# A change to a kernel

A Trainium2 kernel in raw Bass. Each change is traced through the code before it is run; then its result is given, and at the end why.

## The inputs

From the reference program:

~~~python
kernel_name = 'mk_adaln_d2_jaxref_r8_25f4c0'
~~~

The reference program's inputs, by name, type and shape:

~~~text
L0_attn_x: float32 [4, 512, 256]
L0_attn_wq: float32 [256, 256]
L0_attn_bq: float32 [256]
L0_attn_wk: float32 [256, 256]
L0_attn_bk: float32 [256]
L0_attn_wv: float32 [256, 256]
L0_attn_bv: float32 [256]
L0_attn_wo: float32 [256, 256]
L0_attn_bo: float32 [256]
L0_ffn_gate_w: float32 [256, 8]
L0_ffn_w_gate: float32 [8, 256, 176]
L0_ffn_w_up: float32 [8, 256, 176]
L0_ffn_w_down: float32 [8, 176, 256]
L0_ffn_sw_gate: float32 [256, 352]
L0_ffn_sw_up: float32 [256, 352]
L0_ffn_sw_down: float32 [352, 256]
L0_c: float32 [4, 256]
L0_wmod: float32 [256, 1536]
L1_attn_w_q: float32 [256, 2048]
L1_attn_w_kv: float32 [256, 1024]
L1_attn_w_dense: float32 [2048, 256]
L1_ffn_gate_w: float32 [32, 256]
L1_ffn_w1: float32 [32, 128, 256]
L1_ffn_w2: float32 [32, 256, 128]
L1_ffn_w3: float32 [32, 128, 256]
L1_ffn_sw1: float32 [256, 256]
L1_ffn_sw2: float32 [256, 256]
L1_ffn_sw3: float32 [256, 256]
L1_c: float32 [4, 256]
L1_wmod: float32 [256, 1536]
~~~

## The kernel

This version passes the check below. Parts that the changes do not touch are left out, as marked.

~~~python
from contextlib import ExitStack
import numpy as np
import concourse.bass as bass
from concourse import mybir
ALU = mybir.AluOpType
ACT = mybir.ActivationFunctionType
AX = mybir.AxisListType
F32 = mybir.dt.float32
F32R = mybir.dt.float32r
I32 = mybir.dt.int32
U32 = mybir.dt.uint32
P = 128
B, S, D = 4, 512, 256
KT = D // P
TT = S // P
# ... lines 16 to 18 left out
H0, HD0 = 16, 16
GROUP0 = 4
HALF0 = H0 // 4
# ... lines 22 to 27 left out
ROW = D + 2
# ... lines 29 to 32 left out
        self.sem, self.n = sem, 0
    def up(self, by=1):
        self.n += by
        return self.sem, self.n
class Banks:
    def __init__(self, first, n):
        self.first, self.n, self.turn = first, n, 0
        self.free = {first + i: None for i in range(n)}
        self.had = {}
    def next(self):
        for _ in range(self.n):
            bank = self.first + self.turn % self.n
            self.turn += 1
            if bank not in self.had or self.free[bank] is not self.had[bank]:
                self.had[bank] = self.free[bank]
                return bank
        raise AssertionError("no bank is free at this step")
class Kernel:
    def __init__(self, nc, ins, out, stack):
        self.nc, self.ins, self.out, self.stack = nc, ins, out, stack
        self.pe, self.dve, self.act, self.pool, self.sp = nc.tensor, nc.vector, nc.scalar, nc.gpsimd, nc.sync
        self.psum = stack.enter_context(nc.psum_tensor("psum", [P, 8, 512], F32))
# ... lines 55 to 58 left out
        self.mod = [self.sb(stack, f"mod{l}", [P, 12, B]) for l in range(2)]
# ... lines 60 to 63 left out
        self.eps = self.sb(stack, "eps", [P, 1])
        self.c = self.sb(stack, "c", [P, 2, KT, B])
        self.silu_c = self.sb(stack, "silu_c", [P, 2, KT, B])
# ... lines 67 to 74 stand in the diff
            self.fills += [(l, a, min(10, n - a)) for a in range(0, n, 10)]
            self.slots.append(nc.dram_tensor(f"slots{l}", (slot_tiles(n_exp, picked) * P, ROW), F32).ap())
            self.results.append(nc.dram_tensor(f"results{l}", (NT * P * picked, D), F32).ap())
    def sb(self, stack, name, shape, dtype=F32):
        return stack.enter_context(self.nc.sbuf_tensor(name, shape, dtype))
    def sem(self, name):
        if name not in self.counts:
            self.counts[name] = Count(self.stack.enter_context(self.nc.semaphore(name)))
        return self.counts[name]
# ... lines 84 to 94 left out
def begin(k):
    sp, act, pool, ins = k.sp, k.act, k.pool, k.ins
    x_in = ins["x"].rearrange("b (t p) d -> p (b t) d", p=P)
    first, ident = k.sem("dma_x0"), k.sem("dma_ident")
    act.dma_start(k.x[:, 0:TT, :], x_in[:, 0:TT, :]).then_inc(first.sem, 16)
    x0 = first.up(16)
    act.dma_start(k.ident[:, :], ins["ident"]).then_inc(ident.sem, 16)
# ... lines 102 to 112 left out
def load_rest_of_x(k):
    sp, rest = k.sp, k.sem("dma_x")
    x_in = k.ins["x"].rearrange("b (t p) d -> p (b t) d", p=P)
    for b in range(1, B):
        tiles = slice(b * TT, (b + 1) * TT)
        sp.dma_start(k.x[:, tiles, :], x_in[:, tiles, :]).then_inc(rest.sem, 16)
        rest.up(16)
    for t in range(TT, NT):
        k.x_ready[t] = (rest.sem, rest.n)
def fill_slots(k, j, after):
    sp = k.sp
    l, lo, n = k.fills[j]
    fill = k.sem(f"dma_fill{l}")
    if j == 0:
        sp.wait_ge(*k.empty_ready)
    sp.wait_ge(*after)
# ... lines 129 to 164 stand in the diff
        vec.up()
        dve.tensor_scalar(sign, g, 0.0, 2.0, ALU.is_ge, ALU.mult).then_inc(vec.sem, 1)
        dve.wait_ge(*vec.up())
        dve.tensor_tensor(mag, g, neg, ALU.max).then_inc(vec.sem, 1)
        dve.wait_ge(*vec.up())
# ... lines 170 to 177 stand in the diff
        self.xn = k.sb(stack, f"xn_{tag}", [P, n_xn, D])
        self.h32 = k.sb(stack, f"h32_{tag}", [P, n_32, KT, S])
        if n_split:
            self.hh = k.sb(stack, f"h_hi_{tag}", [P, n_split, KT, S], F32R)
# ... lines 182 to 188 stand in the diff
        self.split_free = [None] * max(n_split, 1)
        self.n_xn, self.xn_of = 0, {}
    def vector_stats(self, tiles):
        k, dve, s = self.k, self.k.dve, self.s_stat
        if self.s_xn.n:
            dve.wait_ge(self.s_xn.sem, self.s_xn.n)
        for i, tile in enumerate(tiles):
            if i == 0 or k.x_ready[tile] != k.x_ready[tiles[i - 1]]:
                dve.wait_ge(*k.x_ready[tile])
            dve.bn_stats(k.stats[:, i, :], k.x[:, tile, :]).then_inc(s.sem, 1)
            s.up()
        dve.wait_ge(s.sem, s.n)
        for i in range(len(tiles)):
            dve.bn_aggr(k.mv[:, i, :], k.stats[:, i, :]).then_inc(s.sem, 1)
            s.up()
        self.n = len(tiles)
        self.stats = s.sem, s.n
    def scalar_sd(self):
        k, act = self.k, self.k.act
        act.wait_ge(*k.eps_ready)
        act.wait_ge(*self.stats)
        act.activation(k.lnw[:, 0, 0:self.n], k.mv[:, 0:self.n, 1], ACT.Sqrt,
                       bias=k.eps[:, 0:1]).then_inc(self.s_sd.sem, 1)
        self.sd = self.s_sd.up()
    def vector_rstd(self):
        k, dve, s, n = self.k, self.k.dve, self.s_rstd, self.n
        var = k.mv[:, 0:n, 1]
        sd, r, a, c, rstd = (k.lnw[:, i, 0:n] for i in range(5))
        dve.wait_ge(*self.sd)
        dve.reciprocal(r, sd).then_inc(s.sem, 1)
        dve.wait_ge(*s.up())
        dve.scalar_tensor_tensor(a, var, LN_EPS, r, ALU.add, ALU.mult).then_inc(s.sem, 1)
        dve.wait_ge(*s.up())
        dve.tensor_tensor(c, a, r, ALU.mult).then_inc(s.sem, 1)
        dve.wait_ge(*s.up())
        dve.tensor_scalar(a, c, -0.5, 1.5, ALU.mult, ALU.add).then_inc(s.sem, 1)
        dve.wait_ge(*s.up())
        dve.tensor_tensor(rstd, a, r, ALU.mult).then_inc(s.sem, 1)
        dve.wait_ge(*s.up())
    def vector_xn(self, b, t, at):
# ... lines 229 to 232 left out
        dve.tensor_scalar(self.xn[:, n, :], k.x[:, b * TT + t, :], k.mv[:, at, 0:1], k.lnw[:, 4, at:at + 1],
                          ALU.subtract, ALU.mult).then_inc(self.s_xn.sem, 1)
        self.xn_of[b, t] = n, self.s_xn.up()
    def tensor_turn(self, b, t, banks):
        k, pe = self.k, self.k.pe
        if t == 0:
            self.banks[b] = [banks.next() for _ in range(KT)]
            for bank in self.banks[b]:
                if banks.free[bank]:
                    pe.wait_ge(*banks.free[bank])
        n, ready = self.xn_of[b, t]
        pe.wait_ge(*ready)
        for i in range(KT):
            mm = pe.transpose(k.psum[:, self.banks[b][i], t * P:(t + 1) * P], self.xn[:, n, i * P:(i + 1) * P],
                              k.ident[:, :])
        mm.then_inc(self.s_xT.sem, 1)
        self.xn_free[n] = self.turned[b] = self.s_xT.up()
    def vector_h(self, b, banks, free=None):
# ... lines 251 to 262 stand in the diff
        if self.split_free[slot]:
            act.wait_ge(*self.split_free[slot])
        for i in range(KT):
            act.wait_ge(*self.h_ready[b, i])
            act.activation(self.hh[:, slot, i, :], self.h32[:, b % self.n_32, i, :],
                           ACT.Copy).then_inc(self.s_hi.sem, 1)
            self.h_ready[b, i, "hi"] = self.s_hi.up()
    def gpsimd_lo(self, b):
        k, pool, slot = self.k, self.k.pool, b % self.n_split
        for i in range(KT):
            pool.wait_ge(*self.h_ready[b, i, "hi"])
            pool.tensor_tensor(self.hl[:, slot, i, :], self.h32[:, b % self.n_32, i, :], self.hh[:, slot, i, :],
                               ALU.subtract).then_inc(self.s_lo.sem, 1)
            self.split_ready[b] = self.s_lo.up()
    def split(self, b, i, cols=slice(0, S)):
        return self.hh[:, b % self.n_split, i, cols], self.hl[:, b % self.n_split, i, cols]
def tensor_residual(k, yT, half, bank, ready):
    pe, done = k.pe, k.sem("pe_yT")
# ... lines 281 to 286 left out
    mm.then_inc(done.sem, 1)
    return done.up()
def vector_residual(k, b, half, bank, ready):
    dve, done = k.dve, k.sem("dve_x")
    lo = b * TT + half * (TT // 2)
    xs = k.x[:, lo:lo + TT // 2, :].rearrange("p t d -> p (t d)")
    dve.wait_ge(*ready)
    dve.tensor_tensor(xs, xs, k.psum[:, bank, :], ALU.add).then_inc(done.sem, 1)
# ... lines 295 to 298 left out
def attention0(k):
    ins, psum = k.ins, k.psum
    pe, dve, act, pool, sp = k.pe, k.dve, k.act, k.pool, k.sp
    with ExitStack() as st:
        sb = lambda name, shape, dt=F32: k.sb(st, "a0_" + name, shape, dt)
        NH, NET, NW = 3, 3, 3 * D
# ... lines 305 to 307 left out
        stk = sb("stk", [P, 2, NH, HALF0, S], F32R)
        v = sb("v", [P, B, TT, H0, 32])
        nmax = sb("nmax", [P, 2, TT, GROUP0])
        ncol = sb("ncol", [P, 2, TT, P], F32R)
        nrow = sb("nrow", [8, 2, S], F32R)
        et = sb("et", [P, NET, GROUP0, S])
# ... lines 314 to 316 left out
        norm = Norm(k, early, "a0", 0, 0, 2, 1, n_xn=TT)
        w_hi, w_lo = eb("w_hi", [P, KT * NW], F32R), eb("w_lo", [P, KT * NW], F32R)
        rope, bias = eb("rope", [P, 3, S]), eb("bias", [P, 4])
        qk = eb("qk", [P, 2, 4, S], F32R)
# ... lines 321 to 324 left out
        s_small, s_const = k.sem("dma_small"), k.sem("pool_a0_const")
# ... lines 326 to 328 left out
        s_to, s_stk = [k.sem(f"dma_qk{i}") for i in range(2)], [k.sem(f"dma_stk{i}") for i in range(NH)]
        s_s, s_max, s_ncol, s_nT, s_nrow = k.sem("pe_s"), k.sem("dve_max"), k.sem("pool_ncol"), k.sem("pe_nT"), k.sem("act_nrow")
        s_nmax = [k.sem(f"dma_nmax{i}") for i in range(2)]
        s_sT, s_e, s_pv = k.sem("pe_sT"), k.sem("act_e"), k.sem("pe_pv")
        s_cT, s_rinv, s_ctxn, s_ctx = k.sem("dve_cT"), k.sem("dve_rinv"), k.sem("pool_ctx"), k.sem("dve_ctx")
        s_ctxhi, s_ctxlo = k.sem("act_ctx_hi"), k.sem("pool_ctx_lo")
# ... lines 335 to 341 stand in the diff
        stage_in = {}
        def stage(j):
            at = KT * 6 * D + j * S
            return flat[:, at:at + S]
        def w(i, a, z):
            return w_hi[:, i * NW + a:i * NW + z], w_lo[:, i * NW + a:i * NW + z]
        def sync_stage(j):
            src, hi, lo, c = staged[j]
            one = k.sem(f"dma_stage{j}")
            sp.dma_start(stage(j), src[:, c * S:(c + 1) * S]).then_inc(one.sem, 16)
            stage_in[j] = one.up(16)
        def scalar_stage(j):
            src, hi, lo, c = staged[j]
            act.wait_ge(*stage_in[j])
            act.activation(hi[:, c * S:(c + 1) * S], stage(j), ACT.Copy).then_inc(s_whi.sem, 1)
            stage_in[j, "hi"] = s_whi.up()
        def gpsimd_stage(j):
            src, hi, lo, c = staged[j]
            pool.wait_ge(*stage_in[j, "hi"])
# ... lines 361 to 373 stand in the diff
        sp.dma_start(bias[:, :], ins["b0_qk"]).then_inc(s_small.sem, 16)
        s_small.up(16)
        sp.dma_start(bo[:, :], ins["b0_o"]).then_inc(s_small.sem, 16)
# ... lines 377 to 402 stand in the diff
            pe.wait_ge(*small)
            for j in (n_w, n_w + 1):
                pe.wait_ge(*stage_in[j])
            if g.free[bank]:
                pe.wait_ge(*g.free[bank])
            for m in range(KT):
                for gr in range(GROUP0):
                    c = (gr % 2) * D + m * P
                    mm = pe.matmul(psum[:, bank, m:m + 1], stage(n_w + gr // 2)[:, c:c + P], bvp[:, gr:gr + 1],
# ... lines 412 to 414 left out
        def vector_bias(bank, ready):
            dve.wait_ge(*ready)
            dve.tensor_tensor(bo[:, :], bo[:, :], psum[:, bank, 0:KT], ALU.add).then_inc(s_ot.sem, 1)
            g.free[bank] = s_ot.up()
        qk_bank, qk_done, v_done, v_bank, v_ready = {}, {}, {}, {}, {}
        work_free, qk_free = [None] * 2, [None] * 2
        o_ready, e_ready, hi_ready, lo_ready, written = {}, {}, {}, {}, {}
        def tensor_qk(b, i, odd):
# ... lines 423 to 425 left out
            pe.wait_ge(*norm.split_ready[b])
            if (b, i, odd) == (0, 0, 0):
                pe.wait_ge(*w_ready)
            col = (2 * i + odd) * P
            for kt in range(KT):
                mm = k.mm3(psum[:, n, :], w(kt, col, col + P), norm.split(b, kt), kt == 0, kt == KT - 1)
            mm.then_inc(s_qk.sem, 1)
            qk_done[b, i, odd] = s_qk.up()
        def scalar_rope(b, i):
            n = qk_bank[b, i, 1]
            if work_free[i]:
# ... lines 437 to 443 stand in the diff
            g.free[n] = o_ready[b, i] = s_ropeO.up()
        def vector_rope(b, i):
            n = qk_bank[b, i, 0]
            if work_free[i]:
# ... lines 448 to 454 stand in the diff
            g.free[n] = s_ropeE.up()
            dve.wait_ge(*o_ready[b, i])
            dve.tensor_tensor(turned[:, i, 2, :], turned[:, i, 1, :], rope[:, 2, :], ALU.mult).then_inc(s_ropeE.sem, 1)
            dve.wait_ge(*s_ropeE.up())
            dve.tensor_tensor(turned[:, i, 2, :], turned[:, i, 0, :], turned[:, i, 2, :],
                              ALU.add).then_inc(s_ropeE.sem, 1)
            e_ready[b, i] = s_ropeE.up()
        def scalar_halves(b, i):
            if qk_free[i]:
                act.wait_ge(*qk_free[i])
            act.wait_ge(*o_ready[b, i])
            act.activation(qk[:, i, 2, :], turned[:, i, 1, :], ACT.Copy).then_inc(s_qkhi.sem, 1)
            hi_ready[b, i, 1] = s_qkhi.up()
            act.wait_ge(*e_ready[b, i])
            act.activation(qk[:, i, 0, :], turned[:, i, 2, :], ACT.Copy).then_inc(s_qkhi.sem, 1)
            hi_ready[b, i, 0] = s_qkhi.up()
        def gpsimd_halves(b, i):
            for odd in (1, 0):
                pool.wait_ge(*hi_ready[b, i, odd])
                pool.tensor_tensor(qk[:, i, 2 * odd + 1, :], turned[:, i, 2 - odd, :], qk[:, i, 2 * odd, :],
                                   ALU.subtract).then_inc(s_qklo.sem, 1)
# ... lines 476 to 487 stand in the diff
                pe.wait_ge(*g.free[n])
            for j in range(2):
                t = 2 * pair + j
                for kt in range(KT):
                    mm = k.mm3(psum[:, n, j * D:(j + 1) * D], norm.split(b, kt, slice(t * P, (t + 1) * P)),
                               w(kt, 2 * D, 3 * D), kt == 0, kt == KT - 1)
            mm.then_inc(s_v.sem, 1)
            v_done[b, pair] = s_v.up()
# ... lines 496 to 503 stand in the diff
            g.free[n] = v_ready[b] = s_vc.up()
# ... lines 505 to 540 stand in the diff
            n = 2 * (u % 2)
            if r == 0 and G >= 2:
                dve.wait_ge(*ncol_ready[G - 2])
            dve.wait_ge(*s_done[u])
            dve.tensor_reduce(nmax[:, G % 2, qt, 2 * p:2 * p + 2], psum[:, n:n + 2, :], AX.X, ALU.max,
                              negate=True).then_inc(s_max.sem, 1)
            max_done[u] = s_max.up()
        def gpsimd_ncol(G):
            pairs = ncol[:, G % 2, :, 0:2 * GROUP0].rearrange("p t (h x) -> p t h x", x=2)
            hi, lo = pairs[:, :, :, 0], pairs[:, :, :, 1]
            if G == 0:
                pool.wait_ge(*ncol_zero)
# ... lines 553 to 555 left out
            pool.tensor_copy(hi, nmax[:, G % 2]).then_inc(s_ncol.sem, 1)
            pool.wait_ge(*s_ncol.up())
            pool.tensor_tensor(lo, nmax[:, G % 2], hi, ALU.subtract).then_inc(s_ncol.sem, 1)
# ... lines 559 to 577 left out
        def gpsimd_nmax(G):
            pool.wait_ge(*nrow_ready[G])
            for p in range(2):
                pair = of(G, p)
# ... lines 582 to 587 left out
        def tensor_turned(G, r, hh):
            kt, p = divmod(r, 2)
            u = 2 * (8 * G + r) + hh
            if u >= 2:
                pe.wait_ge(*e_done[u - 2])
            else:
                pe.wait_ge(*g.free[4 + hh])
            if r == 0:
                pe.wait_ge(*nmax_in[G])
            if u == 0:
                pe.wait_ge(*ones_in)
            pair, rows = of(G, p), slice(64 * hh, 64 * hh + 50)
            pe.matmul(psum[:, 4 + hh, :], pair[rows, 1, kt * P:(kt + 1) * P], pair[rows, 0, :], start=True,
                      stop=True).then_inc(s_sT.sem, 1)
            sT_done[u] = s_sT.up()
            if G % 2 and r == 7:
                stk_free[G // 2] = sT_done[u]
        def scalar_exp(G, r, hh):
            kt, p = divmod(r, 2)
            u, n = 2 * (8 * G + r) + hh, TT * G + kt
            if u == 0:
                act.wait_ge(*stage_in[len(staged) - 1, "lo"])
                act.wait_ge(*lo_ready[B - 1, 1])
            if n >= NET and p == 0 and hh == 0:
                act.wait_ge(*pv_done[n - NET])
# ... lines 613 to 622 stand in the diff
                    pe.wait_ge(*g.free[6])
# ... lines 624 to 631 stand in the diff
        cT_done, rinv_done, ctxn_done, ctx_done, ctxhi_done, ctx_ready = ({} for _ in range(6))
        ctx_free = [None] * GROUP0
        blocks = cT[:, :].rearrange("p (c i) -> p c i", i=32)
        def vector_sums(G):
            if G:
                dve.wait_ge(*ctx_done[G - 1])
            else:
                dve.wait_ge(*written[B - 1, 0])
                dve.wait_ge(*written[B - 1, 1])
# ... lines 641 to 646 left out
            dve.reciprocal(rinv[:, :, :], blocks[:, :, HD0:HD0 + 1]).then_inc(s_rinv.sem, 1)
            rinv_done[G] = s_rinv.up()
        def gpsimd_normalise(G):
            pool.wait_ge(*rinv_done[G])
            pool.tensor_tensor(blocks[:, :, 0:HD0], blocks[:, :, 0:HD0],
                               rinv[:, :, :].broadcast_to([P, TT * 4, HD0]), ALU.mult).then_inc(s_ctxn.sem, 1)
# ... lines 653 to 659 left out
        def scalar_ctx(G):
            gr = G % GROUP0
# ... lines 662 to 666 left out
        def gpsimd_ctx(G):
            gr = G % GROUP0
            pool.wait_ge(*ctxhi_done[G])
            pool.tensor_tensor(ctx[:, 1, gr, :], ctx32[:, :], ctx[:, 0, gr, :], ALU.subtract).then_inc(s_ctxlo.sem, 1)
# ... lines 671 to 673 left out
        def tensor_out(b, m):
# ... lines 675 to 677 left out
            if (b, m) == (0, 0):
                pe.wait_ge(*stage_in[len(staged) - 1, "lo"])
            pe.wait_ge(*ctx_ready[GROUP0 * b + GROUP0 - 1])
# ... lines 681 to 688 left out
        def vector_out(b, m):
# ... lines 690 to 692 left out
            dve.tensor_scalar(oT[:, m, :], psum[:, o_bank[b, m], :], bo[:, m:m + 1], k.gate[0][:, 0, m, b:b + 1],
                              ALU.add, ALU.mult).then_inc(s_ot.sem, 1)
            late.free[o_bank[b, m]] = ot_done[b] = s_ot.up()
        def tensor_back(b, half):
            y_bank[b, half] = n = late.next()
            if late.free[n]:
                pe.wait_ge(*late.free[n])
# ... lines 700 to 706 stand in the diff
                        tensor_qk(b - 1, i, odd)
            if b < B:
                for t in range(TT):
                    norm.tensor_turn(b, t, g)
        def early_tensor_v(b):
            if b:
# ... lines 713 to 723 stand in the diff
            if b == 1:
                vector_bias(*bias_at)
# ... lines 726 to 738 stand in the diff
                for i in range(2):
                    scalar_halves(b - 1, i)
                for half in range(2):
                    scalar_v(b - 1, half)
            if b < B:
                norm.scalar_hi(b)
            if b == 1:
                for j in range(n_w, len(staged)):
                    scalar_stage(j)
        def early_gpsimd(b):
            if b:
                for i in range(2):
# ... lines 751 to 759 stand in the diff
        def early_sync(b):
            if b:
                for i in range(2):
# ... lines 763 to 774 left out
        NG = B * H0 // GROUP0
        PER_BATCH = 8 * H0 // GROUP0
        NCOL_AT, NT_AT, EXP_AT, PV_AT, CTX_AT = 8, 9, 13, 16, 23
        OUT_AT, BACK_AT = (53, 55), (59, 61)
        late = Banks(7, 1)
        late.free[7] = g.free[7]
        def groups(s, at, n=1, every=1):
            for G in range(NG):
                r, rest = divmod(s - 8 * G - at, every)
# ... lines 784 to 797 stand in the diff
                d = s - PER_BATCH * b
                if d in OUT_AT:
                    tensor_out(b, OUT_AT.index(d))
                if d in BACK_AT:
                    tensor_back(b, BACK_AT.index(d))
        def vector(s):
            for G, r in groups(s, 0, 8):
# ... lines 805 to 823 left out
        def gpsimd(s):
# ... lines 825 to 832 left out
            half, rest = divmod(s + 18, 16)
# ... lines 834 to 849 left out
        self.kv = [sb(f"wkv_{x}", [P, KT * 2 * G1 * HD1], F32R) for x in ("hi", "lo")]
        self.q = [sb(f"wq_{x}", [P, KT * H1 * HD1], F32R) for x in ("hi", "lo")]
        self.stage = sb("stage", [P, 2, 512])
        self.s_in = [k.sem(f"dma_stage_a1{i}") for i in range(2)]
        self.s_hi, self.s_lo = k.sem("act_w1_hi"), k.sem("pool_w1_lo")
# ... lines 855 to 857 left out
        self.loaded, self.hi, self.lo = {}, {}, {}
# ... lines 859 to 861 left out
        sp, (src, halves, c) = self.k.sp, self.chunks[j]
# ... lines 863 to 865 left out
        self.loaded[j] = self.s_in[j % 2].up(16)
    def scalar_hi(self, j):
        act, (src, halves, c) = self.k.act, self.chunks[j]
# ... lines 869 to 871 left out
        self.hi[j] = self.s_hi.up()
    def gpsimd_lo(self, j):
        pool, (src, halves, c) = self.k.pool, self.chunks[j]
# ... lines 875 to 877 left out
        self.lo[j] = self.s_lo.up()
def attention1(k, weights):
    ins, psum = k.ins, k.psum
    pe, dve, act, pool, sp = k.pe, k.dve, k.act, k.pool, k.sp
    with ExitStack() as st:
        sb = lambda name, shape, dt=F32: k.sb(st, "a1_" + name, shape, dt)
        norm = Norm(k, st, "a1", 1, 0, 2, 1)
        NKV = 2 * G1 * HD1
        wkv, wq = weights.kv, weights.q
        wd = [sb(f"wd_{x}", [P, H1 * D], F32R) for x in ("hi", "lo")]
# ... lines 888 to 893 left out
        et = sb("et", [P, 2, TT, S])
# ... lines 895 to 900 left out
        s_s, s_max, s_e, s_turn = k.sem("pe_s"), k.sem("dve_max"), k.sem("act_e"), k.sem("pe_turn")
# ... lines 902 to 910 left out
        def pair(w_, a, z):
# ... lines 912 to 965 left out
        def scalar_q(b, h):
# ... lines 967 to 969 left out
            act.activation(q[:, h % 2, 0, :], psum[:, q_bank[b, h], :], ACT.Copy,
                           scale=-SCALE1).then_inc(s_qhi.sem, 1)
# ... lines 972 to 977 left out
        s_done, max_done, e_done, norm_done, turn_done, et_done = {}, {}, {}, {}, {}, {}
# ... lines 979 to 981 left out
        def tensor_scores(u):
            b, h, qt = place(u)
            n, W, i = u % 2, (qt + 1) * P, h % 2
            if u >= 2:
                pe.wait_ge(*e_done[u - 2])
            if qt == 0:
                pe.wait_ge(*q_ready[b, h])
            if qt == 0 and h % HPG1 == 0:
                pe.wait_ge(*k_ready[b, h // HPG1])
            mm = k.mm3(psum[:, n, 0:W], (q[:, i, 0, qt * P:W], q[:, i, 1, qt * P:W]),
                       (kT[:, h // HPG1, 0, 0:W], kT[:, h // HPG1, 1, 0:W]), True, True)
            mm.then_inc(s_s.sem, 1)
            s_done[u] = s_s.up()
            if qt == TT - 1:
                q_free[i] = s_done[u]
                k_free[h // HPG1] = s_done[u]
        def vector_max(u):
            b, h, qt = place(u)
# ... lines 1000 to 1008 left out
        def scalar_exp(u):
            b, h, qt = place(u)
# ... lines 1011 to 1025 left out
        def tensor_turn(u):
            n, qt = 2 + u % 2, u % TT
# ... lines 1028 to 1045 left out
        def tensor_pv(b, h, kt):
            i = (H1 * b + h) % 2
            if kt == 0:
                pv_bank[b, h] = n = g.next()
                if g.free[n]:
                    pe.wait_ge(*g.free[n])
                if h == 0:
                    pe.wait_ge(*v_ready[b])
                pe.wait_ge(*et_done[U * b + TT * h + TT - 1])
            n = pv_bank[b, h]
            mm = pe.matmul(psum[:, n, kt * P:S], v[:, b % 2, kt, h // HPG1 * HD1:(h // HPG1 + 1) * HD1],
                           et[:, i, kt, kt * P:S], start=(kt == 0), stop=(kt == TT - 1), skip_group_check=True)
            if kt == TT - 1:
                mm.then_inc(s_pv.sem, 1)
                et_free[i] = pv_done[b, h] = s_pv.up()
                if h == H1 - 1:
                    v_free[b % 2] = pv_done[b, h]
# ... lines 1063 to 1215 left out
def mixture(k, l, n_exp, picked, hid, last, weights1=None):
    ins, psum = k.ins, k.psum
    pe, dve, act, pool, sp = k.pe, k.dve, k.act, k.pool, k.sp
# ... lines 1219 to 1224 left out
    with outer:
        sb = lambda name, shape, dt=F32: k.sb(outer, f"m{l}_" + name, shape, dt)
        norm = Norm(k, outer, f"m{l}", l, 1, 0, B)
# ... lines 1228 to 1231 left out
        silu, hd = sb("silu", [P, 2, hid]), sb("hid", [P, 2, hid])
# ... lines 1233 to 1244 left out
        s_xs, s_to = [k.sem(f"dma_xs{i}") for i in range(5)], k.sem("dve_to")
        s_xsT, s_xTc, s_ys = k.sem("pe_xsT"), k.sem("act_xsT"), k.sem("act_ys")
        s_out = [k.sem(f"dma_results{i}") for i in range(4)]
        banks, gu_banks, hT_banks, y_banks = Banks(0, 2), Banks(2, 2), Banks(4, 2), Banks(6, 2)
# ... lines 1249 to 1257 left out
        with route:
# ... lines 1259 to 1272 left out
            NROWS = 3
# ... lines 1274 to 1276 left out
            NX, NY, NI = 5, 4, 16
# ... lines 1278 to 1281 left out
            sp.dma_start(before[:, :], ins["before"]).then_inc(s_before.sem, 16)
# ... lines 1283 to 1452 left out
                dve.tensor_scalar(w_at[:, :], psum[0:1, at["bank"], 0:P], float(WE), None,
                                  ALU.mult).then_inc(s_places.sem, 1)
# ... lines 1455 to 1615 left out
            def scalar_ys(i):
# ... lines 1617 to 1620 left out
                act.activation(ys[:, i % NY, :], psum[:, y_bank[i], 0:D], ACT.Copy,
                               scale=to[:, i % NI, 1:2]).then_inc(s_ys.sem, 1)
# ... lines 1623 to 1632 left out
            SH, ROWS_AT, PER_ROW = B + 7, B + 6, max(1, picked // 2)
# ... lines 1634 to 1664 left out
            def vector(s):
# ... lines 1666 to 1681 left out
                t, odd = divmod(s - ROWS_AT, PER_ROW)
# ... lines 1683 to 1697 left out
            def scalar(s):
# ... lines 1699 to 1705 left out
                t, odd = divmod(s - ROWS_AT, PER_ROW)
# ... lines 1707 to 1729 left out
            def gpsimd(s):
                t, odd = divmod(s - ROWS_AT, PER_ROW)
# ... lines 1732 to 1744 left out
            for s in range(SL + n_tiles + 3):
# ... lines 1746 to 1748 left out
                if 1 <= s < 1 + B:
                    for t in range(TT):
                        norm.vector_xn(s - 1, t, (s - 1) * TT + t)
# ... lines 1752 to 1759 stand in the diff
        k.barrier()
        with ExitStack() as combine:
            cb = lambda name, shape, dt=F32: k.sb(combine, f"l{l}_" + name, shape, dt)
            NR, NA = 6, 4
# ... lines 1764 to 1769 left out
            def sync_res(t):
                if t >= NR:
                    sp.wait_ge(*res_free[t - NR])
# ... lines 1773 to 1775 left out
            def vector_sum(t):
                a, width, src = acc[:, t % NA, :], picked * D, res[:, t % NR, :]
                dve.wait_ge(*res_in[t])
                while width > D:
                    width //= 2
                    dve.tensor_tensor(a[:, 0:width], src[:, 0:width], src[:, width:2 * width],
                                      ALU.add).then_inc(s_cd.sem, 1)
                    dve.wait_ge(*s_cd.up())
                    res_free.setdefault(t, (s_cd.sem, s_cd.n))
                    src = a
                dve.tensor_tensor(a[:, 0:D], a[:, 0:D], gate_rows[:, t // TT, :], ALU.mult).then_inc(s_cd.sem, 1)
                acc_done[t] = s_cd.up()
            def gpsimd_sum(t):
                a, width, src = acc[:, t % NA, :], picked * D, res[:, t % NR, :]
# ... lines 1790 to 1792 left out
                while width > D:
# ... lines 1794 to 1798 left out
                    src = a
# ... lines 1800 to 1848 left out
def pack_experts(gate, up, down):
    e, _, h = gate.shape
# ... lines 1851 to 1900 left out
~~~

## The check

Each version is built for the chip and then run in the instruction-level simulator with its race detector on. The run must end, and the outputs must be finite and agree with the reference within bounds. A version can fail by a data race, a semaphore race, a deadlock, NaN or inf, wrong values, a read of memory that it has not written, or a refusal by the build. The simulator fills memory that was never written with NaN and refuses most reads of bytes that still belong to an earlier tile. The race detector takes semaphore waits and drains, with what follows from them, as order. Queue order serves between TensorE's matmuls and transposes, except in the row-tile case below; on another engine it does not order a compute instruction's write after an earlier compute instruction's read, whatever the distance. It also counts as data races, when nothing orders them, two engines on one PSUM bank and 32-partition quadrant, reads included; two matmuls from different row tiles of one tiling mode into one bank and quadrant; and two Pool instructions in which different Q7 cores both read or both write the same 16 partitions, the cores being counted from each operand's start partition. A wait on an engine's compute instruction covers its earlier compute instructions. Most reads of SBUF or PSUM bytes last written under another tensor's name are refused, padding included.

## Change 1, to the kernel above

~~~diff
--- before.py
+++ after.py
@@ -67,8 +67,8 @@
         self.gate_work = self.sb(stack, "gate_work", [P, 2, 3, 2, KT, B])
         self.empty = self.sb(stack, "empty", [P, ROW])
         self.x_ready = {}
-        self.mod_ready = {}
-        self.stacks = nc.dram_tensor("stacks", (B, 2, 2, 6, P // 2, S), F32).ap()
+        self.mod_ready, self.mod_in = {}, {}
+        self.stacks = nc.dram_tensor("stacks", (B, 2, 2, 2, 2, HD0 // 2, H0 // 2, S), F32).ap()
         self.slots, self.results, self.fills, self.slots_ready = [], [], [], {}
         for l, (n_exp, picked) in enumerate(((E0, K0), (E1, K1))):
             n = slot_tiles(n_exp, picked)
@@ -129,36 +129,52 @@
     sp.dma_start(k.slots[l][lo * P:(lo + n) * P, :].rearrange("(n p) c -> p n c", p=P),
                  k.empty[:, :].unsqueeze(1).broadcast_to([P, n, ROW])).then_inc(fill.sem, 16)
     k.slots_ready[l] = fill.up(16)
-def modulation(k, l, w, bank, bank_free):
-    pe, dve, act, sp, ins = k.pe, k.dve, k.act, k.sp, k.ins
-    c, sc, mod = k.c, k.silu_c, k.mod[l]
-    loaded, silu, done, vec = k.sem(f"dma_mod{l}"), k.sem("act_silu_c"), k.sem("pe_mod"), k.sem("dve_mod")
-    sp.dma_start(c[:, l], ins[f"c{l}"]).then_inc(loaded.sem, 16)
-    loaded.up(16)
-    sp.dma_start(w, ins[f"wmod{l}"].rearrange("(k p) n -> p k n", p=P)).then_inc(loaded.sem, 16)
-    loaded.up(16)
-    act.wait_ge(loaded.sem, loaded.n)
-    act.activation(sc[:, l], c[:, l], ACT.Silu).then_inc(silu.sem, 1)
-    silu_c = silu.up()
+FIRST, REST = range(0, 4), range(4, 12)
+def load_modulation(k, l, w, parts):
+    sp, ins = k.sp, k.ins
+    src = ins[f"wmod{l}"].rearrange("(k p) n -> p k n", p=P)
+    for n, part in enumerate(parts):
+        loaded = k.sem(f"dma_mod{l}_{n}")
+        if n == 0:
+            sp.dma_start(k.c[:, l], ins[f"c{l}"]).then_inc(loaded.sem, 16)
+            loaded.up(16)
+        cols = slice(part[0] * P, (part[-1] + 1) * P)
+        sp.dma_start(w[:, :, cols], src[:, :, cols]).then_inc(loaded.sem, 16)
+        k.mod_in[l, part[0]] = loaded.up(16)
+def scalar_modulation(k, l, first):
+    act, silu = k.act, k.sem("act_silu_c")
+    act.wait_ge(*k.mod_in[l, first])
+    act.activation(k.silu_c[:, l], k.c[:, l], ACT.Silu).then_inc(silu.sem, 1)
+    k.silu_ready = silu.up()
+def tensor_modulation(k, l, w, part, bank, bank_free):
+    pe, done = k.pe, k.sem("pe_mod")
     if bank_free:
         pe.wait_ge(*bank_free)
-    pe.wait_ge(*silu_c)
-    ps = k.psum[:, bank, 0:12 * B].rearrange("p (m b) -> p m b", b=B)
-    for m in range(12):
+    pe.wait_ge(*k.silu_ready)
+    pe.wait_ge(*k.mod_in[l, part[0]])
+    for m in part:
         for i in range(KT):
-            mm = pe.matmul(ps[:, m, :], w[:, i, m * P:(m + 1) * P], sc[:, l, i, :], start=(i == 0),
-                           stop=(i == KT - 1))
+            mm = pe.matmul(k.psum[:, bank, m * B:(m + 1) * B], w[:, i, m * P:(m + 1) * P], k.silu_c[:, l, i, :],
+                           start=(i == 0), stop=(i == KT - 1))
     mm.then_inc(done.sem, 1)
-    t_mm = done.up()
-    dve.wait_ge(*t_mm)
-    dve.tensor_copy(mod[:, :, :], ps).then_inc(vec.sem, 1)
+    k.mod_done = done.up()
+    return k.mod_done
+def vector_modulation(k, l, part, bank):
+    dve, mod, vec = k.dve, k.mod[l], k.sem("dve_mod")
+    lo, hi = part[0], part[-1] + 1
+    dve.wait_ge(*k.mod_done)
+    dve.tensor_copy(mod[:, lo:hi, :], k.psum[:, bank, lo * B:hi * B].rearrange("p (m b) -> p m b", b=B)
+                    ).then_inc(vec.sem, 1)
     bank_read = vec.up()
     dve.wait_ge(*bank_read)
     for j in (1, 4):
-        v = mod[:, 2 * j:2 * j + 2, :]
-        dve.tensor_scalar(v, v, 1.0, None, ALU.add).then_inc(vec.sem, 1)
-        vec.up()
+        if 2 * j in part:
+            v = mod[:, 2 * j:2 * j + 2, :]
+            dve.tensor_scalar(v, v, 1.0, None, ALU.add).then_inc(vec.sem, 1)
+            k.mod_ready[l, j // 3] = vec.up()
     for n, j in enumerate((2, 5)):
+        if 2 * j not in part:
+            continue
         g = mod[:, 2 * j:2 * j + 2, :]
         neg, sign, mag = (k.gate_work[:, l, i, n] for i in range(3))
         dve.tensor_scalar(neg, g, -1.0, None, ALU.mult).then_inc(vec.sem, 1)
@@ -170,8 +186,8 @@
         dve.tensor_scalar(neg, mag, 0.25, None, ALU.max).then_inc(vec.sem, 1)
         dve.wait_ge(*vec.up())
         dve.scalar_tensor_tensor(k.gate[l][:, n], sign, -1.0, neg, ALU.add, ALU.mult).then_inc(vec.sem, 1)
-        k.mod_ready[l] = vec.up()
-    return t_mm, bank_read
+        vec.up()
+    return bank_read
 class Norm:
     def __init__(self, k, stack, tag, l, which, n_split, n_32, n_xn=2):
         self.k, self.l, self.which, self.n_split, self.n_32 = k, l, which, n_split, n_32
@@ -182,7 +198,7 @@
             self.hl = k.sb(stack, f"h_lo_{tag}", [P, n_split, KT, S], F32R)
         self.s_stat, self.s_sd, self.s_rstd = k.sem("dve_stats"), k.sem("act_sd"), k.sem("dve_rstd")
         self.s_xn, self.s_xT, self.s_h = k.sem("dve_xn"), k.sem("pe_xT"), k.sem("dve_h")
-        self.s_hi, self.s_lo = k.sem("act_h_hi"), k.sem("pool_h_lo")
+        self.s_hi, self.s_lo, self.s_ha = k.sem("act_h_hi"), k.sem("pool_h_lo"), k.sem("act_h")
         self.xn_free = [None] * n_xn
         self.turned, self.h_ready, self.split_ready = {}, {}, {}
         self.banks = {}
@@ -251,12 +267,22 @@
         k, dve, j, mod, s = self.k, self.k.dve, 3 * self.which, self.k.mod[self.l], self.s_h
         if free:
             dve.wait_ge(*free)
-        dve.wait_ge(*k.mod_ready[self.l])
+        dve.wait_ge(*k.mod_ready[self.l, self.which])
         dve.wait_ge(*self.turned[b])
         for i in range(KT):
             dve.tensor_scalar(self.h32[:, b % self.n_32, i, :], k.psum[:, self.banks[b][i], :],
                               mod[:, 2 * (j + 1) + i, b:b + 1], mod[:, 2 * j + i, b:b + 1],
                               ALU.mult, ALU.add).then_inc(s.sem, 1)
+            banks.free[self.banks[b][i]] = self.h_ready[b, i] = s.up()
+    def scalar_h(self, b, banks, free=None):
+        k, act, j, mod, s = self.k, self.k.act, 3 * self.which, self.k.mod[self.l], self.s_ha
+        if free:
+            act.wait_ge(*free)
+        act.wait_ge(*k.mod_ready[self.l, self.which])
+        act.wait_ge(*self.turned[b])
+        for i in range(KT):
+            act.activation(self.h32[:, b % self.n_32, i, :], k.psum[:, self.banks[b][i], :], ACT.Identity,
+                           bias=mod[:, 2 * j + i, b:b + 1], scale=mod[:, 2 * (j + 1) + i, b:b + 1]).then_inc(s.sem, 1)
             banks.free[self.banks[b][i]] = self.h_ready[b, i] = s.up()
     def scalar_hi(self, b):
         k, act, slot = self.k, self.k.act, b % self.n_split
@@ -335,7 +361,7 @@
         s_o, s_ot = k.sem("pe_o"), k.sem("dve_o")
         flat = et[:, :, :, :].rearrange("p a b c -> p (a b c)")
         turned = flat[:, 0:6 * S].rearrange("p (i x s) -> p i x s", i=2, x=3)
-        wmod = flat[:, 0:KT * 6 * D].rearrange("p (k n) -> p k n", k=KT)
+        wmod = v[:, 2:4].rearrange("p b t h c -> p (b t h c)")[:, 0:KT * 6 * D].rearrange("p (k n) -> p k n", k=KT)
         staged = [(ins["w0_qkv"], w_hi, w_lo, c) for c in range(KT * NW // S)]
         staged += [(ins["w0_o"], wo_hi, wo_lo, c) for c in range(GROUP0 * D // S)]
         n_w = KT * NW // S
@@ -361,13 +387,8 @@
             pool.tensor_tensor(lo[:, c * S:(c + 1) * S], stage(j), hi[:, c * S:(c + 1) * S],
                                ALU.subtract).then_inc(s_wlo.sem, 1)
             stage_in[j, "lo"] = s_wlo.up()
-        g = Banks(0, 8)
-        norm.vector_stats(range(TT))
-        norm.scalar_sd()
-        norm.vector_rstd()
-        first = g.next()
-        wmod_read, g.free[first] = modulation(k, 0, wmod, first, None)
-        for j in range(len(staged)):
+        load_modulation(k, 0, wmod, (FIRST,))
+        for j in range(n_w):
             sync_stage(j)
         sp.dma_start(rope[:, :, :], ins["rope"]).then_inc(s_small.sem, 16)
         s_small.up(16)
@@ -377,26 +398,38 @@
         s_small.up(16)
         sp.dma_start(bvp[:, :], ins["b0_v"]).then_inc(s_small.sem, 16)
         small = s_small.up(16)
+        load_rest_of_x(k)
+        src = ins["wmod0"].rearrange("(k p) n -> p k n", p=P)
+        s_rest = k.sem("dma_mod0_rest")
+        sp.dma_start(wmod[:, :, REST[0] * P:], src[:, :, REST[0] * P:]).then_inc(s_rest.sem, 16)
+        k.mod_in[0, REST[0]] = s_rest.up(16)
+        for j in range(n_w, len(staged)):
+            sync_stage(j)
         s_ones = k.sem("dma_ones")
+        pool.memset(ncol[:, :, :, :].rearrange("p a b c -> p (a b c)").bitcast(F32), 0.0).then_inc(s_const.sem, 1)
+        ncol_zero = s_const.up()
         for row in (48, 112):
             pool.dma_start(stk[row:row + 2, 1].rearrange("p a b c -> p (a b c)"),
                            ins["ones"].bitcast(F32R)).then_inc(s_ones.sem, 16)
             ones_in = s_ones.up(16)
-        load_rest_of_x(k)
-        pool.memset(v[:, :, :, :, :].rearrange("p a b c d -> p (a b c d)"), 1.0).then_inc(s_const.sem, 1)
-        v_ones = s_const.up()
-        pool.memset(ncol[:, :, :, :].rearrange("p a b c -> p (a b c)").bitcast(F32), 0.0).then_inc(s_const.sem, 1)
-        ncol_zero = s_const.up()
-        pool.wait_ge(*small)
-        pool.tensor_scalar(bias[:, 1:2], bias[:, 1:2], HD0 ** -0.5, None, ALU.mult).then_inc(s_const.sem, 1)
-        bias_ready = s_const.up()
         act.wait_ge(*k.ident_ready)
         act.activation(ident_r[:, :], k.ident[:, :], ACT.Copy).then_inc(s_ident.sem, 1)
         ident_r_ready = s_ident.up()
+        scalar_modulation(k, 0, FIRST[0])
+        norm.vector_stats(range(TT))
+        norm.scalar_sd()
         for j in range(n_w):
             scalar_stage(j)
             gpsimd_stage(j)
         w_ready = stage_in[n_w - 1, "lo"]
+        pool.wait_ge(*small)
+        pool.tensor_scalar(bias[:, 1:2], bias[:, 1:2], HD0 ** -0.5, None, ALU.mult).then_inc(s_const.sem, 1)
+        bias_ready = s_const.up()
+        pool.memset(v[:, 0:2].rearrange("p a b c d -> p (a b c d)"), 1.0).then_inc(s_const.sem, 1)
+        v_ones = {0: s_const.up()}
+        g = Banks(0, 8)
+        mod_bank = [g.next()]
+        tensor_modulation(k, 0, wmod, FIRST, mod_bank[0], None)
         pe.wait_ge(*k.ident_ready)
         def tensor_bias():
             bank = g.next()
@@ -437,7 +470,6 @@
                 act.wait_ge(*work_free[i])
             if (b, i) == (0, 0):
                 act.wait_ge(*bias_ready)
-                act.wait_ge(*wmod_read)
             act.wait_ge(*qk_done[b, i, 1])
             act.activation(turned[:, i, 1, :], psum[:, n, :], ACT.Identity, bias=bias[:, 2 * i + 1:2 * i + 2],
                            scale=1.0 if i else HD0 ** -0.5).then_inc(s_ropeO.sem, 1)
@@ -448,7 +480,6 @@
                 dve.wait_ge(*work_free[i])
             if (b, i) == (0, 0):
                 dve.wait_ge(*bias_ready)
-                dve.wait_ge(*wmod_read)
             dve.wait_ge(*qk_done[b, i, 0])
             dve.scalar_tensor_tensor(turned[:, i, 0, :], psum[:, n, :], bias[:, 2 * i:2 * i + 1], rope[:, i, :],
                                      ALU.add, ALU.mult).then_inc(s_ropeE.sem, 1)
@@ -476,12 +507,11 @@
                 work_free[i] = lo_ready[b, i] = s_qklo.up()
         def sync_to(b, i):
             sp.wait_ge(*lo_ready[b, i])
-            for x, blocks in enumerate((((0, 1), (2,), (3, 4), (5,)), ((0, 2), (1,), (3, 5), (4,)))[i]):
-                for block in blocks:
-                    for hh in range(2):
-                        sp.dma_start(k.stacks[b, i, hh, block],
-                                     qk[64 * hh:64 * hh + 64, i, x, :].bitcast(F32)).then_inc(s_to[i].sem, 16)
-                        written[b, i] = qk_free[i] = s_to[i].up(16)
+            for odd in range(2):
+                for x in range(2):
+                    sp.dma_start(k.stacks[b, i, odd, x].rearrange("h r p s -> (h r p) s"),
+                                 qk[:, i, 2 * odd + x, :].bitcast(F32)).then_inc(s_to[i].sem, 16)
+                    written[b, i] = qk_free[i] = s_to[i].up(16)
         def tensor_v(b, pair):
             v_bank[b, pair] = n = g.next()
             if g.free[n]:
@@ -496,8 +526,8 @@
             norm.split_free[b % 2] = v_done[b, pair]
         def scalar_v(b, pair):
             n = v_bank[b, pair]
-            if (b, pair) == (0, 0):
-                act.wait_ge(*v_ones)
+            if b in v_ones and pair == 0:
+                act.wait_ge(*v_ones[b])
             act.wait_ge(*v_done[b, pair])
             act.activation(v[:, b, 2 * pair:2 * pair + 2, :, 0:HD0],
                            psum[:, n, :].rearrange("p (t h c) -> p t h c", t=2, c=HD0), ACT.Copy).then_inc(s_vc.sem, 1)
@@ -505,36 +535,42 @@
         stk_in, stk_free = {}, {}
         def gpsimd_stack(half):
             b, slot = half // 2, half % NH
+            pairs = slice(HALF0 * (half % 2), HALF0 * (half % 2 + 1))
             if half >= NH:
                 pool.wait_ge(*stk_free[half - NH])
             for i in range(2):
                 pool.wait_ge(*written[b, i])
                 for hh in range(2):
-                    src = k.stacks[b, i, hh].bitcast(F32R).rearrange("k (i p) s -> (k i) p s", p=2 * HALF0)
-                    pool.dma_start(stk[64 * hh:64 * hh + 48, i, slot],
-                                   src[:, HALF0 * (half % 2):HALF0 * (half % 2 + 1), :]).then_inc(s_stk[slot].sem, 16)
+                    src = k.stacks[b, i, :, :, hh, :, pairs, :].bitcast(F32R)
+                    if i == 0:
+                        both, other = src[:, 0:1].broadcast_to([2, 2, HD0 // 2, HALF0, S]), src[:, 1]
+                    else:
+                        both, other = src, src[:, 0]
+                    dst = stk[64 * hh:64 * hh + 48, i, slot]
+                    pool.dma_start(dst[0:32].rearrange("(e x r) p s -> e x r p s", e=2, x=2),
+                                   both).then_inc(s_stk[slot].sem, 16)
+                    s_stk[slot].up(16)
+                    pool.dma_start(dst[32:48].rearrange("(e r) p s -> e r p s", e=2), other).then_inc(s_stk[slot].sem, 16)
                     stk_in[half] = s_stk[slot].up(16)
         s_done, max_done, ncol_ready, nT_bank, nT_done, nrow_ready, nmax_in = ({} for _ in range(7))
         def of(G, p):
             return stk[:, :, (G // 2) % NH, 2 * (G % 2) + p]
-        def tensor_scores(G, r):
+        def tensor_scores(G, r, hh):
             p, qt = divmod(r, TT)
             u = 8 * G + r
             n = 2 * (u % 2)
-            if u >= 2:
+            if u < 2:
+                pe.wait_ge(*g.free[n + hh])
+            elif hh == 1:
                 pe.wait_ge(*max_done[u - 2])
-            else:
-                for bank in (n, n + 1):
-                    pe.wait_ge(*g.free[bank])
-            if r == 0:
+            if r == 0 and hh == 1:
                 pe.wait_ge(*stk_in[G // 2])
-            pair = of(G, p)
-            for hh in range(2):
-                rows = slice(64 * hh, 64 * hh + 48)
-                mm = pe.matmul(psum[:, n + hh, :], pair[rows, 0, qt * P:(qt + 1) * P], pair[rows, 1, :], start=True,
-                               stop=True)
-            mm.then_inc(s_s.sem, 1)
-            s_done[u] = s_s.up()
+            pair, rows = of(G, p), slice(64 * hh, 64 * hh + 48)
+            mm = pe.matmul(psum[:, n + hh, :], pair[rows, 0, qt * P:(qt + 1) * P], pair[rows, 1, :], start=True,
+                           stop=True)
+            if hh == 0:
+                mm.then_inc(s_s.sem, 1)
+                s_done[u] = s_s.up()
         def vector_max(G, r):
             p, qt = divmod(r, TT)
             u = 8 * G + r
@@ -613,10 +649,11 @@
             act.wait_ge(*sT_done[u])
             act.activation(et[:, n % NET, 2 * p + hh, :], psum[:, 4 + hh, :], ACT.Exp).then_inc(s_e.sem, 1)
             e_done[u] = s_e.up()
-        def tensor_pv(G, kt):
+        def tensor_pv(G, kt, half):
             b, gr = divmod(G, H0 // GROUP0)
             n = TT * G + kt
-            if kt == 0:
+            q = slice(half * S // 2, (half + 1) * S // 2)
+            if kt == 0 and half == 0:
                 if G:
                     pe.wait_ge(*cT_done[G - 1])
                 else:
@@ -624,8 +661,8 @@
                 pe.wait_ge(*v_ready[b])
             pe.wait_ge(*e_done[4 * n + 3])
             for j in range(GROUP0):
-                mm = pe.matmul(psum[32 * j:32 * j + 32, 6, :], v[:, b, kt, GROUP0 * gr + j, :],
-                               et[:, n % NET, j, :], start=(kt == 0), stop=(kt == TT - 1),
+                mm = pe.matmul(psum[32 * j:32 * j + 32, 6, q], v[:, b, kt, GROUP0 * gr + j, :],
+                               et[:, n % NET, j, q], start=(kt == 0), stop=(kt == TT - 1),
                                tile_position=(0, 32 * j), skip_group_check=True)
             mm.then_inc(s_pv.sem, 1)
             pv_done[n] = s_pv.up()
@@ -700,7 +737,14 @@
             oT_free[0] = y_done[b, half] = tensor_residual(k, oT, half, n, ot_done[b])
         def vector_back(b, half):
             late.free[y_bank[b, half]] = vector_residual(k, b, half, y_bank[b, half], y_done[b, half])
+        def gpsimd_ones():
+            pool.wait_ge(*k.mod_done)
+            pool.memset(v[:, 2:4].rearrange("p a b c d -> p (a b c d)"), 1.0).then_inc(s_const.sem, 1)
+            v_ones[2] = s_const.up()
         def early_tensor(b):
+            if b == 2:
+                mod_bank[:] = [g.next()]
+                tensor_modulation(k, 0, wmod, REST, mod_bank[0], g.free[mod_bank[0]])
             if b:
                 for i in range(2):
                     for odd in (1, 0):
@@ -713,11 +757,12 @@
                 for half in range(2):
                     tensor_v(b - 1, half)
         def early_vector_norm(b):
-            if 0 < b < B:
+            if b < B:
                 norm.vector_rstd()
-            if b < B:
                 for t in range(TT):
                     norm.vector_xn(b, t, t)
+            if b == 0:
+                g.free[mod_bank[0]] = vector_modulation(k, 0, FIRST, mod_bank[0])
             if b + 1 < B:
                 norm.vector_stats(range((b + 1) * TT, (b + 2) * TT))
         def early_vector(b):
@@ -726,13 +771,15 @@
             if b:
                 for i in range(2):
                     vector_rope(b - 1, i)
-            if b < B:
-                norm.vector_h(b, g, norm.split_ready.get(b - 1))
+            if b == 2:
+                g.free[mod_bank[0]] = vector_modulation(k, 0, REST, mod_bank[0])
         def early_scalar_rope(b):
             if b:
                 scalar_rope(b - 1, 0)
                 scalar_rope(b - 1, 1)
         def early_scalar(b):
+            if b < B:
+                norm.scalar_h(b, g, norm.split_ready.get(b - 1))
             if b + 1 < B:
                 norm.scalar_sd()
             if b:
@@ -751,9 +798,11 @@
                     gpsimd_halves(b - 1, i)
             if b == 2:
                 gpsimd_stack(0)
-                gpsimd_stack(1)
             if b < B:
                 norm.gpsimd_lo(b)
+            if b == 2:
+                gpsimd_ones()
+                gpsimd_stack(1)
             if b == 1:
                 for j in range(n_w, len(staged)):
                     gpsimd_stage(j)
@@ -784,14 +833,14 @@
                 if 0 <= r < n and rest == 0:
                     yield G, r
         def tensor(s):
-            for G, r in groups(s, EXP_AT, 8):
-                tensor_turned(G, r, 0)
-            for G, r in groups(s, 0, 8):
-                tensor_scores(G, r)
-            for G, r in groups(s, EXP_AT, 8):
-                tensor_turned(G, r, 1)
-            for G, kt in groups(s, PV_AT, TT, 2):
-                tensor_pv(G, kt)
+            for hh in range(2):
+                for G, r in groups(s, EXP_AT, 8):
+                    tensor_turned(G, r, hh)
+                for G, r in groups(s, 0, 8):
+                    tensor_scores(G, r, 1 - hh)
+                if hh == 0:
+                    for G, r in groups(s, PV_AT, 8):
+                        tensor_pv(G, *divmod(r, 2))
             for G, r in groups(s, NT_AT):
                 tensor_nT(G)
             for b in range(B):
@@ -1752,8 +1801,11 @@
                         norm.tensor_turn(s - 1, t, banks)
                     norm.vector_h(s - 1, banks)
                 if s == SH + 2 and not last:
+                    load_modulation(k, l + 1, wmod, [range(12)])
+                    scalar_modulation(k, l + 1, 0)
                     n = y_banks.next()
-                    y_banks.free[n] = modulation(k, l + 1, wmod[:, :, :], n, y_banks.free[n])[1]
+                    tensor_modulation(k, l + 1, wmod, range(12), n, y_banks.free[n])
+                    y_banks.free[n] = vector_modulation(k, l + 1, range(12), n)
                 scalar(s)
                 vector_late(s)
                 gpsimd(s)
~~~

### Trace

1. The diff, in order.
 - `stacks` becomes (B,2,2,2,2,8,8,S). `mod_ready` is keyed (l, which), and `mod_in` is new.
 - `modulation` splits into load, scalar, tensor and vector parts over FIRST (m 0–3) and REST (m 4–11).
 - `Norm` gains `s_ha` and `scalar_h`.
 - `wmod` moves from `et` to `v[:, 2:4]`. DMA order, pool memsets and the `wmod_read` waits change.
 - `sync_to` and `gpsimd_stack` use the new stacks layout.
 - `scalar_v` waits on `v_ones[b]`.
 - `tensor_scores` is issued one hh at a time.
 - `tensor_pv` is issued in two 256-column halves of bank 6.
 - `gpsimd_ones` and REST modulation are added at b==2, and the early phase uses `scalar_h`.
 - `tensor(s)` interleaves scores, turned and pv. The mixture calls the split modulation.

2. Does the modulation split cover its readers? FIRST copies m 0..3, adds 1 to m 2,3 (j=1), and sets `mod_ready[0, 0]`. `scalar_h` with which=0 reads bias m 0,1 and scale m 2,3, so that wait covers both. REST copies m 4..11, sets `mod_ready[0, 1]` for j=4, then forms the gates for j=2 and j=5. The REST copy touches mod[:, 4:12] only, disjoint from what ACT reads. `vector_out` reads the gate on DVE at step 54 after waiting on a PE result. That result depends on later DVE work, which covers the gate writes.

3. Does `wmod` fit and survive in `v`? `v[:, 2:4]` holds 2·4·16·32 = 4096 floats and wmod needs 2·1536 = 3072. DMA writes it under the name `v`; PE waits `k.mod_in[l, part[0]]` for each part. The memset of `v[:, 2:4]` comes after `pool.wait_ge(*k.mod_done)`, emitted at b==2 when REST has been issued, since `vector_rope` and the halves of that step need the tensor step's entries. `scalar_v(2, 0)` waits `v_ones[2]`. Batches 0 and 1 are covered by `v_ones[0]`. In `et`, `turned` takes floats 0..3071 and stages start at 3072, so dropping `wmod_read` leaves nothing shared. These close.

4. Can `scalar_h` overwrite h32 too early? For b=1 it waits `split_ready[0]`, the Pool subtraction, which itself waited for the ACT hi copy. Both earlier readers of the one h32 slot are covered. It reads PSUM after `turned[b]`, and its bank release carries its own semaphore. Identity with [P,1] bias and scale is an ordinary ACTIVATE.

5. Do the stack rows still pair? For i=0, rows 0:32 hold even-hi, even-hi, odd-hi, odd-hi, and rows 32:48 hold even-lo, odd-lo. For i=1, they are even-hi, even-lo, odd-hi, odd-lo, then even-hi, odd-hi. The products are hi·hi, hi·lo and lo·hi for both parities, the same six as before in another order. Semaphore: 8 DMAs of 16 make 128 per half, and only the last value is waited on.
 The destination `dst[0:32].rearrange("(e x r) p s -> e x r p s", e=2, x=2)` splits partitions into several dims. The Trainium skill's DMA page warns that later dims stepping partitions mis-address on chip. Here the three dims are contiguous and can fold into one of 32 rows; whether the builder folds them is not printed. This stays an open risk.

6. Scores order. At u=0 (n=0), hh=1 waits `g.free[1]` and `stk_in[0]`, then hh=0 waits `g.free[0]` and increments `s_s`. At u=2, hh=1 comes first and waits `max_done[0]`, and hh=0 follows on the same queue. `s_done[u]` sits on the later matmul, which covers the earlier one. Rows 0–47 write bank n and rows 64–111 write bank n+1; turned uses 4+hh. Row tiles therefore never share a bank here.

7. Do pv counters agree with the new schedule? Half 1 of key tile n is emitted at step 17+2n, and the exp that reuses the slot waits `pv_done[n - NET]`. The half-1 value for n−3 is recorded at step 11+2n, before the turned matmul at 13+2n. The last half for G comes at 23+8G, equal to `CTX_AT`; `vector_max` at offset 0 needs `s_done` of the same step, so tensor is emitted before vector. The e_done index is 16G+4kt+3 = 4n+3, which is right.

8. Does accumulation in bank 6 survive the halving? The old code wrote all 512 columns per matmul with `start=(kt == 0)`. The new sequence for G=0 and j=0 (partitions 0–31, quadrant 0) is:
 - Step 16, kt=0, half=0: start=True clears bank 6 × quadrant 0 and writes columns 0:256, setting their bits.
 - Step 17, kt=0, half=1: start is again `kt == 0`, True. It writes columns 256:512, but the PSUM page says the first matmul of a group clears written bits over the whole 2 KiB bank on the written quadrant, not just its own columns. Bits of 0:256 are now clear.
 - Step 18, kt=1, half=0: start=False finds the bits of 0:256 clear, so it overwrites the kt=0 sum instead of adding.
 - Step 19, kt=1, half=1: bits of 256:512 are set, so it adds.
 - Steps 20 to 23 (kt 2,3): both halves add.
 
9. Could something rescue this? The quadrants j=1..3 follow the same pattern. No matmul in `tensor_pv` reissues kt=0 for half 0, and no zeroing follows. `skip_group_check=True` is on the call, so the group check is turned off. For every group G, queries 0..255 lose keys 0..127. The ones column at HD0 loses the same terms, so the reciprocal remains finite and the context becomes a softmax over the remaining 384 keys.

10. Early bank rotation, briefly. FIRST takes bank 0, freed in `early_vector_norm(0)`. REST takes a bank whose release it waits on, and frees it in `early_vector(2)`. No cycle appears: REST waits on earlier-step releases, on `k.silu_ready`, which PE already waited for at FIRST, and on a DMA. The left-out early loop fixes the exact numbers.

11. Weighing. The cleared bits in step 8 occur on every schedule, without a race, hang or unwritten read, and half the query rows of attention 0 lose a quarter of their keys. That changes x before routing, so finite outputs should disagree with the reference beyond bounds. The partition-split DMA in step 5 is a lesser, uncertain risk. The forecast is wrong values from `start=(kt == 0)` on two halves of one bank.

Verdict before the run: it gives wrong values (chance of passing: 6 in 100).

### Result

The version was refused by the build.

~~~text
AssertionError: Cannot rearrange SBTensorHandle or PSumTensorHandle across different partitions
  line 1879, in adaln_program: attention0(k)
  line 822, in attention0: early_gpsimd(b)
  line 800, in early_gpsimd: gpsimd_stack(0)
  line 550, in gpsimd_stack: pool.dma_start(dst[0:32].rearrange("(e x r) p s -> e x r p s", e=2, x=2),
~~~

## Trying a fix

Step 5 named this as an open risk: at line 550 `dst[0:32].rearrange` splits the SBUF partition dimension, and the builder refuses it; the `dst[32:48]` split is the same slip. Each 8-partition block can be given its own plain slice. Step 8's double `start` on bank 6 is mended too.

~~~diff
--- before.py
+++ after.py
@@ -543,14 +543,10 @@
                 for hh in range(2):
                     src = k.stacks[b, i, :, :, hh, :, pairs, :].bitcast(F32R)
-                    if i == 0:
-                        both, other = src[:, 0:1].broadcast_to([2, 2, HD0 // 2, HALF0, S]), src[:, 1]
-                    else:
-                        both, other = src, src[:, 0]
                     dst = stk[64 * hh:64 * hh + 48, i, slot]
-                    pool.dma_start(dst[0:32].rearrange("(e x r) p s -> e x r p s", e=2, x=2),
-                                   both).then_inc(s_stk[slot].sem, 16)
-                    s_stk[slot].up(16)
-                    pool.dma_start(dst[32:48].rearrange("(e r) p s -> e r p s", e=2), other).then_inc(s_stk[slot].sem, 16)
-                    stk_in[half] = s_stk[slot].up(16)
+                    parts = ((0, 0, 1), (0, 1, 0))[i]
+                    for e in range(2):
+                        for row, x in zip((16 * e, 16 * e + 8, 32 + 8 * e), parts):
+                            pool.dma_start(dst[row:row + 8], src[e, x]).then_inc(s_stk[slot].sem, 16)
+                            stk_in[half] = s_stk[slot].up(16)
         s_done, max_done, ncol_ready, nT_bank, nT_done, nrow_ready, nmax_in = ({} for _ in range(7))
         def of(G, p):
@@ -663,5 +659,5 @@
             for j in range(GROUP0):
                 mm = pe.matmul(psum[32 * j:32 * j + 32, 6, q], v[:, b, kt, GROUP0 * gr + j, :],
-                               et[:, n % NET, j, q], start=(kt == 0), stop=(kt == TT - 1),
+                               et[:, n % NET, j, q], start=(kt == 0 and half == 0), stop=(kt == TT - 1),
                                tile_position=(0, 32 * j), skip_group_check=True)
             mm.then_inc(s_pv.sem, 1)
~~~

Every destination is now a plain slice of 8 partitions matched by an [8, 4, 512] source, with the six products in the same row order. A half takes 24 DMAs, 384 counts, and the last value is waited on. In `tensor_pv` one start per quadrant clears the bank, so half 1 of key tile 0 overwrites cleared columns and later tiles add. The left-out early loop and a hidden race in the new schedule remain the main risks. Chance of passing: 77 in 100.

The patched version passed the check.

The patched version passed, so the build takes the plain slices; it was not run on a chip. The patch cures the refusal and adds no wait. It gives up the merged loads: a half takes 24 DMAs where the change had 8. The `start` edit was not tested alone. The other place to mend is the `stacks` layout, so that more rows lie in one run.

## Why change 1 failed

The build's rule, as the message states it, is that an SBUF or PSUM handle is not rearranged across partitions. The Trainium skill's DMA page gives the ground: an SBUF access pattern takes its partition from dim 0 alone. Before the change the rearrange stood on the DRAM side, `"k (i p) s -> (k i) p s"`, and `stk[64 * hh:64 * hh + 48, i, slot]` was a plain slice.

The second place, `start=(kt == 0)` in `tensor_pv`, had no part in the refusal and rests on the skill's PSUM page: a starting matmul clears the written bits of its whole bank on the quadrants it writes. Before the change one matmul wrote all 512 columns, so one start served each quadrant.

On a chip. The build refuses this version, so no program exists and nothing reaches a chip.

The trace in hindsight. Step 5 quoted the refused rearrange and cited the DMA page's warning, then supposed that three contiguous dims might fold into 32 rows. Step 11 called it "a lesser, uncertain risk" and forecast wrong values. A refusal at build comes before any value is computed, so the two places were ranked in the wrong order.

Step 8 named a second fault, `start=(kt == 0)` on both halves of bank 6. The build never reached a run with that line, and the patched version changed it together with the DMAs. No run shows its effect alone; it rests on the whole-bank clearing of bits.

To carry over. When a change reshapes an SBUF or PSUM operand, or the SBUF side of a DMA, with a rearrange that splits the leading dim, check that partitions are stepped by dim 0 alone; weigh a refusal there ahead of any wrong value found later.
